# A change to a kernel

A Trainium2 kernel in Tile. Each change is traced through the code before it is run; then its result is given, and at the end why.

## The inputs

The reference program's inputs, by name, type and shape:

~~~text
L0_attn_a_x: float32 [2, 2048, 512]
L0_attn_a_W_rvk: float32 [1536, 512]
L0_attn_a_W_out: float32 [512, 512]
L0_attn_a_time_decay: float32 [512]
L0_attn_a_time_first: float32 [512]
L0_attn_b_in_proj_w: float32 [2048, 512]
L0_attn_b_conv_w: float32 [1024, 1, 4]
L0_attn_b_conv_b: float32 [1024]
L0_attn_b_x_proj_w: float32 [160, 1024]
L0_attn_b_dt_proj_w: float32 [1024, 128]
L0_attn_b_dt_proj_b: float32 [1024]
L0_attn_b_A_log: float32 [1024, 16]
L0_attn_b_D_param: float32 [1024]
L0_attn_b_out_proj_w: float32 [512, 1024]
L0_ffn_lut: float32 [16]
L0_ffn_gate_idx: int32 [1376, 512]
L0_ffn_up_idx: int32 [1376, 512]
L0_ffn_down_idx: int32 [512, 1376]
~~~

## The kernel

This version passes the check below.

~~~python
from contextlib import ExitStack
import concourse.bass as bass
import concourse.tile as tile
from concourse import mybir
from concourse.masks import make_identity
from concourse._compat import with_exitstack
F32 = mybir.dt.float32
I32 = mybir.dt.int32
AF = mybir.ActivationFunctionType
ALU = mybir.AluOpType
PSUM = bass.MemoryType.PSUM
DRAM = bass.MemoryType.DRAM
P = 128
NTOK = 4096
SEQ = 2048
C = 512
KC = C // P
FF = 1376
NF = (FF + P - 1) // P
NLUT = 16
DI = 1024
ND = DI // P
NS = 16
RK = 128
KCONV = 4
EPS = 1e-5
TA = 512
TB = 256
SLOTS = 32
NQ = NS // 4
TINY = 1e27
HUGE = 1e30
def rows(i):
    return min(P, FF - i * P)
class Line:
    def __init__(self):
        self.items = []
    def at(self, t, fn, *args):
        self.items.append((t, len(self.items), fn, args))
    def emit(self):
        for _, _, fn, args in sorted(self.items, key=lambda item: item[:2]):
            fn(*args)
@with_exitstack
def block_kernel(ctx: ExitStack, tc: tile.TileContext, a: dict, out: bass.AP):
    nc = tc.nc
    V, S, G, PE = nc.vector, nc.scalar, nc.gpsimd, nc.tensor
    const = ctx.enter_context(tc.tile_pool(name="const", bufs=1))
    dram = ctx.enter_context(tc.tile_pool(name="dram", bufs=1, space=DRAM))
    ident = const.tile([P, P], F32, name="ident")
    make_identity(nc, ident)
    mhalf = const.tile([P, 4], F32, name="mhalf")
    G.memset(mhalf, -0.5)
    lut = const.tile([P, NLUT], F32, name="lut")
    nc.sync.dma_start(lut, a["lut"].partition_broadcast(P))
    wff = [dram.tile([P, 3 * C], F32, name=f"wff{i}") for i in range(NF)]
    x1d = [dram.tile([TA, C], F32, name=f"x1d{i}") for i in range(NTOK // TA)]
    def layernorm_T(xt, n, xnT, small, new_xn, trp):
        st = small.tile([P, n, 6], F32, tag="st", name="st")
        mv = small.tile([P, n, 2], F32, tag="mv", name="mv")
        rs = small.tile([P, n, 1], F32, tag="rs", name="rs")
        for j in range(n):
            V.bn_stats(st[:, j, :], xt(j))
            V.bn_aggr(mv[:, j, :], st[:, j, :])
        G.tensor_scalar(rs, mv[:, :, 1:2], EPS, None, ALU.add)
        G.tensor_tensor(rs[:, :, 0], rs[:, :, 0], mhalf[:, :n], ALU.pow)
        for j in range(n):
            xn = new_xn()
            V.tensor_scalar(xn, xt(j), mv[:, j, 0:1], rs[:, j, :], ALU.subtract, ALU.mult)
            tr = trp.tile([P, KC, P], F32, tag="mm", name="tr")
            for k in range(KC):
                PE.transpose(tr[:, k, :], xn[:, k * P : (k + 1) * P], ident)
            S.copy(xnT[:, :, j * P : (j + 1) * P], tr)
    with ExitStack() as pa:
        wpool = pa.enter_context(tc.tile_pool(name="a_w", bufs=1))
        xp = pa.enter_context(tc.tile_pool(name="a_x", bufs=2))
        xnp = pa.enter_context(tc.tile_pool(name="a_xn", bufs=2))
        small = pa.enter_context(tc.tile_pool(name="a_small", bufs=2))
        carp = pa.enter_context(tc.tile_pool(name="a_car", bufs=2))
        wk = pa.enter_context(tc.tile_pool(name="a_wk", bufs=11))
        lp = pa.enter_context(tc.tile_pool(name="a_lut", bufs=1))
        mmp = pa.enter_context(tc.tile_pool(name="a_mm", bufs=5, space=PSUM))
        lkp = pa.enter_context(tc.tile_pool(name="a_lk", bufs=3, space=PSUM))
        wcol = wpool.tile([P, KC], F32, name="wcol")
        ucol = wpool.tile([P, KC], F32, name="ucol")
        nc.sync.dma_start(wcol, a["time_decay"])
        nc.sync.dma_start(ucol, a["time_first"])
        S.activation(wcol, wcol, AF.Exp)
        V.tensor_scalar(wcol, wcol, -1.0, None, ALU.mult)
        wu = wpool.tile([P, KC], F32, name="wu")
        nwu = wpool.tile([P, KC], F32, name="nwu")
        V.tensor_tensor(wu, wcol, ucol, ALU.add)
        V.tensor_scalar(nwu, wu, -1.0, None, ALU.mult)
        wrvk = wpool.tile([P, KC, 3 * C], F32, name="wrvk")
        wout = wpool.tile([P, KC, C], F32, name="wout")
        def load_x(i):
            xt = xp.tile([P, TA // P, C], F32, tag="x", name="x")
            nc.sync.dma_start(
                xt, a["x"][i * TA : (i + 1) * TA, :].rearrange("(j p) c -> p j c", p=P)
            )
            return xt
        first = load_x(0)
        for k in range(KC):
            nc.sync.dma_start(wrvk[:, k, :], a["w_rvk"][k * P : (k + 1) * P, :])
        nc.sync.dma_start(wout, a["w_out"].rearrange("(k p) d -> p k d", p=P))
        poly = wpool.tile([P, NLUT], I32, name="poly")
        V.tensor_copy(poly, lut.bitcast(I32))
        for k in range(4):
            half = poly.rearrange("p (a t b) -> p a t b", t=2, b=1 << k)
            V.tensor_tensor(half[:, :, 1, :], half[:, :, 1, :], half[:, :, 0, :], ALU.bitwise_xor)
        def lookup(i):
            def it(name, bufs=1):
                return lp.tile([P, 3 * C], I32, tag=name, name=name, bufs=bufs)
            ix = it("ix", 2)
            nc.sync.dma_start(ix, a["idx"][i])
            m = [it(f"m{k}") for k in range(4)]
            for k in range(4):
                V.tensor_scalar(m[k], ix, 31 - k, 31, ALU.logical_shift_left,
                                ALU.arith_shift_right)
            m01 = it("m01")
            V.tensor_tensor(m01, m[0], m[1], ALU.bitwise_and)
            def low(to, hi):
                c = [poly[:, 4 * hi + i : 4 * hi + i + 1] for i in range(4)]
                V.tensor_scalar(to, m[0], c[1], c[0], ALU.bitwise_and, ALU.bitwise_xor)
                V.scalar_tensor_tensor(to, m[1], c[2], to, ALU.bitwise_and, ALU.bitwise_xor)
                V.scalar_tensor_tensor(to, m01, c[3], to, ALU.bitwise_and, ALU.bitwise_xor)
            g, t = it("g"), it("t", 2)
            low(t, 3)
            V.tensor_tensor(t, t, m[2], ALU.bitwise_and)
            low(g, 2)
            V.tensor_tensor(t, t, g, ALU.bitwise_xor)
            V.tensor_tensor(t, t, m[3], ALU.bitwise_and)
            low(g, 1)
            V.tensor_tensor(g, g, m[2], ALU.bitwise_and)
            V.tensor_tensor(t, t, g, ALU.bitwise_xor)
            low(g, 0)
            V.tensor_tensor(t, t, g, ALU.bitwise_xor)
            nc.sync.dma_start(wff[i], t.bitcast(F32))
        BF16 = mybir.dt.bfloat16
        rest = wpool.tile([P, NLUT], F32, name="rest")
        wide = wpool.tile([P, NLUT], F32, name="wide")
        V.tensor_copy(rest, lut)
        pieces = wpool.tile([P, 3, NLUT, P], BF16, name="pieces")
        for q in range(3):
            piece = wpool.tile([P, NLUT], BF16, name=f"piece{q}")
            V.tensor_copy(piece, rest)
            V.tensor_copy(wide, piece)
            V.tensor_tensor(rest, rest, wide, ALU.subtract)
            for j in range(NLUT):
                S.activation(pieces[:, q, j, :], ident, AF.Copy, scale=wide[:, j : j + 1])
        def lookup_pe(i):
            ix = lp.tile([P, 3 * C], I32, tag="ix", name="ix", bufs=2)
            nc.sync.dma_start(ix, a["idx"][i])
            ixb = lp.tile([P, 3 * C], BF16, tag="ixb", name="ixb", bufs=1)
            S.copy(ixb, ix)
            w = [lkp.tile([P, C], F32, tag="lk", name="lk") for _ in range(3)]
            for j in range(NLUT):
                one = lp.tile([P, 3 * C], BF16, tag="one", name="one", bufs=3)
                V.tensor_scalar(one, ixb, float(j), None, ALU.is_equal)
                for q in range(3):
                    for b in range(3):
                        PE.matmul(w[b], lhsT=pieces[:, q, j, :], rhs=one[:, b * C : (b + 1) * C],
                                  start=(j == 0 and q == 0), stop=(j == NLUT - 1 and q == 2))
            t = lp.tile([P, 3 * C], I32, tag="t", name="t", bufs=2)
            for b in range(3):
                S.copy(t.bitcast(F32)[:, b * C : (b + 1) * C], w[b])
            nc.sync.dma_start(wff[i], t.bitcast(F32))
        nchunk = NTOK // TA
        car = None
        for ci in range(nchunk):
            xt = first if ci == 0 else load_x(ci)
            xnT = xp.tile([P, KC, TA], F32, tag="xnT", name="xnT")
            layernorm_T(lambda j: xt[:, j, :], TA // P, xnT, small,
                        lambda: xnp.tile([P, C], F32, tag="xn", name="xn"), mmp)
            yT = xp.tile([P, KC, TA], F32, tag="yT", name="yT", bufs=1)
            for c in range(KC):
                def proj(which):
                    ps = mmp.tile([P, TA], F32, tag="mm", name="ps")
                    lo = which * C + c * P
                    for k in range(KC):
                        PE.matmul(ps, lhsT=wrvk[:, k, lo : lo + P], rhs=xnT[:, k, :],
                                  start=(k == 0), stop=(k == KC - 1))
                    return ps
                def t(name):
                    return wk.tile([P, TA], F32, tag="wk", name=name)
                k_ps, r_ps, v_ps = proj(2), proj(0), proj(1)
                w1 = wcol[:, c : c + 1]
                er = t("er")
                S.activation(er, r_ps, AF.Exp, scale=-1.0)
                st3 = wk.tile([P, 3, TA + 1], F32, tag="opq", name="opq", bufs=2)
                o, pp, qq = (st3[:, d, :] for d in range(3))
                if ci % (SEQ // TA) == 0:
                    V.memset(o[:, 0:1], -1e38)
                    V.memset(pp[:, 0:1], 0.0)
                    V.memset(qq[:, 0:1], 0.0)
                else:
                    S.copy(st3[:, :, 0], car[:, :, c])
                if c == 0:
                    nxt = carp.tile([P, 3, KC], F32, tag="car", name="car")
                old, new = slice(0, TA), slice(1, TA + 1)
                V.tensor_tensor_scan(o[:, new], w1.to_broadcast([P, TA]), k_ps, o[:, 0:1],
                                     ALU.add, ALU.max)
                e = t("e")
                V.scalar_tensor_tensor(e, o[:, old], w1, k_ps, ALU.add, ALU.subtract)
                a2, aa = (mmp.tile([P, TA], F32, tag="mm", name=n) for n in ("a2", "aa"))
                b2, bb, aaS = t("b2"), t("bb"), t("aaS")
                S.activation(b2, e, AF.Relu)
                S.activation(b2, b2, AF.Exp, scale=-1.0)
                S.activation(a2, e, AF.Relu, scale=-1.0)
                S.activation(a2, a2, AF.Exp, scale=-1.0)
                S.activation(bb, e, AF.Relu, bias=nwu[:, c : c + 1])
                S.activation(bb, bb, AF.Exp, scale=-1.0)
                S.activation(aaS, e, AF.Relu, bias=wu[:, c : c + 1], scale=-1.0)
                S.activation(aaS, aaS, AF.Exp, scale=-1.0)
                S.copy(aa, aaS)
                bv, vb = t("bv"), t("vb")
                V.tensor_tensor(bv, b2, v_ps, ALU.mult)
                V.tensor_tensor(vb, bb, v_ps, ALU.mult)
                V.tensor_tensor_scan(pp[:, new], a2, bv, pp[:, 0:1], ALU.mult, ALU.add)
                V.tensor_tensor_scan(qq[:, new], a2, b2, qq[:, 0:1], ALU.mult, ALU.add)
                S.copy(nxt[:, :, c], st3[:, :, TA])
                G.tensor_tensor(aaS, aaS, pp[:, old], ALU.mult)
                G.tensor_tensor(vb, aaS, vb, ALU.add)
                V.tensor_tensor(aa, aa, qq[:, old], ALU.mult)
                V.tensor_tensor(aa, aa, bb, ALU.add)
                V.scalar_tensor_tensor(aa, er, 1.0, aa, ALU.add, ALU.mult)
                V.reciprocal(aa, aa)
                V.tensor_tensor(yT[:, c, :], vb, aa, ALU.mult)
            car = nxt
            for j in range(TA // P):
                po = mmp.tile([P, C], F32, tag="mm", name="po")
                for k in range(KC):
                    PE.matmul(po, lhsT=yT[:, k, j * P : (j + 1) * P], rhs=wout[:, k, :],
                              start=(k == 0), stop=(k == KC - 1))
                V.tensor_tensor(xt[:, j, :], xt[:, j, :], po, ALU.add)
            nc.sync.dma_start(x1d[ci].rearrange("(j p) c -> p j c", p=P), xt)
            for i in range(NF * ci // nchunk, NF * (ci + 1) // nchunk):
                (lookup_pe if i % 2 else lookup)(i)
    with ExitStack() as pb:
        NWS, LEAD = 18, 8.0
        wpool = pb.enter_context(tc.tile_pool(name="b_w", bufs=1))
        xp = pb.enter_context(tc.tile_pool(name="b_x", bufs=8))
        wsp = pb.enter_context(tc.tile_pool(name="b_ws", bufs=NWS))
        tp = pb.enter_context(tc.tile_pool(name="b_T", bufs=4))
        hp = pb.enter_context(tc.tile_pool(name="b_h", bufs=7))
        up = pb.enter_context(tc.tile_pool(name="b_u", bufs=2))
        dp = pb.enter_context(tc.tile_pool(name="b_d", bufs=2))
        dbp = pb.enter_context(tc.tile_pool(name="b_db", bufs=6))
        accp = pb.enter_context(tc.tile_pool(name="b_acc", bufs=10))
        bcp = pb.enter_context(tc.tile_pool(name="b_bc", bufs=2))
        sgp = pb.enter_context(tc.tile_pool(name="b_sg", bufs=3))
        wk = pb.enter_context(tc.tile_pool(name="b_wk", bufs=2))
        small = pb.enter_context(tc.tile_pool(name="b_small", bufs=2))
        bcd_p = pb.enter_context(tc.tile_pool(name="b_bcd", bufs=2, space=DRAM))
        mmp = pb.enter_context(tc.tile_pool(name="b_mm", bufs=5, space=PSUM))
        dap = pb.enter_context(tc.tile_pool(name="b_dA", bufs=3, space=PSUM))
        cw = wpool.tile([P, ND, KCONV], F32, name="cw")
        cb = wpool.tile([P, ND], F32, name="cb")
        dtb = wpool.tile([P, ND], F32, name="dtb")
        dcol = wpool.tile([P, ND], F32, name="dcol")
        acol = wpool.tile([P, ND, NS], F32, name="acol")
        for tl, nm in ((cw, "conv_w"), (cb, "conv_b"), (dtb, "dt_b"), (dcol, "D"), (acol, "A_log")):
            nc.sync.dma_start(tl, a[nm])
        S.activation(acol, acol, AF.Exp)
        V.tensor_scalar(acol, acol, -1.0, -1.0 / TINY, ALU.mult, ALU.min)
        hst = wpool.tile([P, ND, NS], F32, name="hst")
        h0 = wpool.tile([P, ND, NS], F32, name="h0")
        G.memset(hst, 0.0)
        cst = wpool.tile([P, ND, KCONV - 1], F32, name="cst")
        wxp = wpool.tile([P, ND, RK + 2 * NS], F32, name="wxp")
        wdt = wpool.tile([P, DI], F32, name="wdt")
        nc.sync.dma_start(wxp, a["x_proj"].rearrange("(k p) d -> p k d", p=P))
        nc.sync.dma_start(wdt, a["dt_proj"])
        nchunk = NTOK // TB
        NJ = TB // P
        AT = dict(total=0.33, y=0.8, decay=1.21, grow=2.09, fold=1.06, gates=(2.16, 2.45, 25.66,
                  27.84), front=(5.83, 5.99, 7.39, 7.89), f2=(8.76, 8.77, 12.81, 14.35, 15.01,
                  16.17), f1=(21.25, 21.73, 22.74, 24.29, 28.1, 26.05), f2d=16.73, f1d=29.27,
                  x=10.88, step0=20.93, step1=9.71, step=2.01, exp=0.09, log=1.5, fix=1.99, du=2.95,
                  carry=3.37, zero=4.03, proj=1.94, frontln=2.97, f2ln=5.36, f1ln=18.5, store=23.2,
                  taps=1.25, conv=0.16, unit=1.77, add=0.71, silu=-0.26, hT=0.34, scale=0.37,
                  turn=1.08, gsilu=0.28)
        line = Line()
        xs = {}
        def mm(name="ps"):
            return mmp.tile([P, 2, TB], F32, tag="mm", name=name)
        class Stream:
            def __init__(self):
                self.wanted = []
            def piece(self, first, last, src):
                box = {}
                self.wanted.append((first, len(self.wanted), last, src, box))
                return box
            def lay(self):
                self.wanted.sort(key=lambda p: p[:2])
                free = []
                for n, (first, _, last, src, box) in enumerate(self.wanted):
                    t = first - LEAD
                    if n >= NWS:
                        t = max(t, max(free[: n - NWS + 1]) + 0.001)
                    assert t < first, (n, t, first)
                    free.append(last)
                    line.at(t, self.load, src, box)
            def load(self, src, box):
                box["w"] = wsp.tile([P, C], F32, tag="w", name="w")
                nc.sync.dma_start(box["w"], src)
        stream = Stream()
        def load_x(ci):
            xs[ci] = []
            for j in range(NJ):
                x1 = xp.tile([P, C], F32, tag="x", name="x")
                r = (ci * TB + j * P) % TA
                nc.sync.dma_start(x1, x1d[(ci * TB + j * P) // TA][r : r + P, :])
                xs[ci].append(x1)
        def store_x(ci):
            for j in range(NJ):
                r = ci * TB + j * P
                nc.sync.dma_start(out[r : r + P, :], xs[ci][j])
            del xs[ci]
        def ln(t, ci, box):
            def stats():
                box["xnT"] = tp.tile([P, KC, TB], F32, tag="xnT", name="xnT")
                st = small.tile([P, NJ, 6], F32, tag="st", name="st")
                mv = small.tile([P, NJ, 2], F32, tag="mv", name="mv")
                rs = small.tile([P, NJ, 1], F32, tag="rs", name="rs")
                for j in range(NJ):
                    V.bn_stats(st[:, j, :], xs[ci][j])
                    V.bn_aggr(mv[:, j, :], st[:, j, :])
                G.tensor_scalar(rs, mv[:, :, 1:2], EPS, None, ALU.add)
                G.tensor_tensor(rs[:, :, 0], rs[:, :, 0], mhalf[:, :NJ], ALU.pow)
                nrs = small.tile([P, NJ, 1], F32, tag="nrs", name="nrs")
                G.tensor_scalar(nrs, rs, -1.0, None, ALU.mult)
                box["mv"], box["rs"], box["nrs"] = mv, rs, nrs
            def scale(j):
                box["xn", j] = wk.tile([P, C], F32, tag="xn", name="xn")
                nm = small.tile([P, 1], F32, tag=f"nm{j}", name="nm")
                S.activation(nm, box["mv"][:, j, 0:1], AF.Copy, scale=box["nrs"][:, j, :])
                S.activation(box["xn", j], xs[ci][j], AF.Identity, bias=nm, scale=box["rs"][:, j, :])
            def turn(j):
                tr = mmp.tile([P, KC, P], F32, tag="mm", name="tr")
                for k in range(KC):
                    PE.transpose(tr[:, k, :], box["xn", j][:, k * P : (k + 1) * P], ident)
                S.copy(box["xnT"][:, :, j * P : (j + 1) * P], tr)
            line.at(t, stats)
            for j in range(NJ):
                line.at(t + AT["scale"] + 0.1 * j, scale, j)
                line.at(t + AT["turn"] + 0.1 * j, turn, j)
        def residual(t, dt, ci, n, lhsT, src):
            po = []
            w = [stream.piece(t + dt * i, t + dt * i + 0.01, src(i)) for i in range(n)]
            def first():
                for j in range(NJ):
                    po.append(mmp.tile([P, C], F32, tag="mm", name="po"))
            def one(i):
                lw = lhsT(i)
                m = lw.shape[0]
                for j in range(NJ):
                    PE.matmul(po[j], lhsT=lw[:, j * P : (j + 1) * P], rhs=w[i]["w"][:m],
                              start=(i == 0), stop=(i == n - 1))
            def add(j):
                V.tensor_tensor(xs[ci][j], xs[ci][j], po[j], ALU.add)
            line.at(t, first)
            for i in range(n):
                line.at(t + dt * i + 0.005, one, i)
            for j in range(NJ):
                line.at(t + dt * n + AT["add"] + 0.15 * j, add, j)
        def feed_forward(t_ln, times, td, dtd, ci):
            box, hT, ps = {}, {}, {}
            ln(t_ln, ci, box)
            def product(w, m, to):
                w = w["w"].rearrange("p (k f) -> p k f", k=KC)
                for k in range(KC):
                    PE.matmul(to[:m], lhsT=w[:, k, :m], rhs=box["xnT"][:, k, :],
                              start=(k == 0), stop=(k == KC - 1))
            def half(i, j, w):
                if i + 1 < NF:
                    ps[i, j] = mm("pgu"[j : j + 2])
                    for n in range(2):
                        product(w[n], P, ps[i, j][:, n, :])
                else:
                    if j == 0:
                        ps[i, 0] = ps[i, 1] = mm()
                    product(w[0], rows(i), ps[i, j][:, j, :])
            def gate(i):
                h = hp.tile([P, 2, TB], F32, tag="hT", name="hT")
                hT[i], hT[i + 1] = h[: rows(i), 0, :], h[:, 1, :]
                if i + 1 < NF:
                    S.activation(h, ps[i, 0], AF.Silu)
                else:
                    m = rows(i)
                    S.activation(h[:m, 0, :], ps[i, 0][:m, 0, :], AF.Silu)
                ps[i, "h"] = h
            def close(i):
                h = ps[i, "h"]
                if i + 1 < NF:
                    V.tensor_tensor(h, h, ps[i, 1], ALU.mult)
                else:
                    m = rows(i)
                    V.tensor_tensor(h[:m, 0, :], h[:m, 0, :], ps[i, 0][:m, 1, :], ALU.mult)
            for i, ti in zip(range(0, NF, 2), times):
                d = 0.65 if i + 1 < NF else 0.3
                for j in range(2):
                    tj = ti + d * j
                    w = [stream.piece(tj, tj + 0.01, wff[i + n][:, j * C : (j + 1) * C])
                         for n in range(min(2, NF - i))]
                    line.at(tj + 0.005, half, i, j, w)
                line.at(ti + d + AT["silu"], gate, i)
                line.at(ti + 2 * d + AT["hT"], close, i)
            residual(td, dtd, ci, NF, lambda i: hT[i], lambda i: wff[i][:, 2 * C :])
        def front(t_ln, times, tx, ci, box):
            ln(t_ln, ci, box)
            xin, ps = {}, {}
            def product(cp, w):
                ps[cp] = mm()
                for j in range(2):
                    wj = w[j]["w"].rearrange("p (k f) -> p k f", k=KC)
                    for k in range(KC):
                        PE.matmul(ps[cp][:, j, :], lhsT=wj[:, k, :], rhs=box["xnT"][:, k, :],
                                  start=(k == 0), stop=(k == KC - 1))
            def copy(cp):
                two = slice(2 * cp, 2 * cp + 2)
                x = xin[cp] = wk.tile([P, 2, TB + KCONV - 1], F32, tag="xin", name="xin")
                if ci % (SEQ // TB) == 0:
                    G.memset(x[:, :, : KCONV - 1], 0.0)
                else:
                    S.copy(x[:, :, : KCONV - 1], cst[:, two, :])
                S.copy(x[:, :, KCONV - 1 :], ps[cp])
                S.copy(cst[:, two, :], x[:, :, TB:])
                for j in range(2):
                    c = 2 * cp + j
                    S.activation(ps[cp][:, j, :], ps[cp][:, j, :], AF.Identity,
                                 bias=cb[:, c : c + 1], scale=cw[:, c, KCONV - 1 : KCONV])
            def taps(cp, j):
                c = 2 * cp + j
                for i in range(KCONV - 1):
                    V.scalar_tensor_tensor(ps[cp][:, j, :], xin[cp][:, j, i : i + TB],
                                           cw[:, c, i : i + 1], ps[cp][:, j, :], ALU.mult, ALU.add)
            def unit(cp):
                if cp == 0:
                    box["u"] = up.tile([P, ND, TB], F32, tag="u", name="u")
                S.activation(box["u"][:, 2 * cp : 2 * cp + 2, :], ps[cp], AF.Silu)
            for cp, tp_ in enumerate(times):
                w = [stream.piece(tp_, tp_ + 0.01, a["in_proj"][2 * cp + j]) for j in range(2)]
                line.at(tp_ + 0.005, product, cp, w)
                line.at(tp_ + AT["conv"], copy, cp)
                for j in range(2):
                    line.at(tp_ + AT["taps"] + 0.35 * j, taps, cp, j)
                line.at(tp_ + AT["unit"], unit, cp)
            def x_product():
                p2 = mm()
                for j, (lo, m) in enumerate(((0, RK), (RK, 2 * NS))):
                    for c in range(ND):
                        PE.matmul(p2[:m, j, :], lhsT=wxp[:, c, lo : lo + m], rhs=box["u"][:, c, :],
                                  start=(c == 0), stop=(c == ND - 1))
                bcs = wk.tile([2 * NS, TB], F32, tag="bcs", name="bcs", bufs=1)
                S.copy(bcs, p2[: 2 * NS, 1, :])
                box["dtl"] = wk.tile([P, TB], F32, tag="dtl", name="dtl")
                S.copy(box["dtl"], p2[:, 0, :])
                box["bcd"] = bcd_p.tile([2 * NS, TB], F32, tag="bcd", name="bcd")
                nc.sync.dma_start(box["bcd"], bcs)
            line.at(tx, x_product)
        def step_size(t, box, half):
            ps, w1, lt = {}, {}, {}
            def product(q):
                if q == 0:
                    box["dl", half] = dp.tile([P, 4, TB], F32, tag="dl", name="dl")
                    box["du", half] = dp.tile([P, 4, TB], F32, tag="du", name="du")
                dl = box["dl", half]
                ps[q] = mm()
                for j in range(2):
                    c = 4 * half + 2 * q + j
                    PE.matmul(ps[q][:, j, :], lhsT=wdt[:, c * P : (c + 1) * P], rhs=box["dtl"],
                              start=True, stop=True)
                for j in range(2):
                    c = 4 * half + 2 * q + j
                    S.activation(dl[:, 2 * q + j, :], ps[q][:, j, :], AF.Relu, bias=dtb[:, c : c + 1])
                    S.activation(ps[q][:, j, :], ps[q][:, j, :], AF.Abs, bias=dtb[:, c : c + 1])
            def grow(q):
                S.activation(ps[q], ps[q], AF.Exp, scale=-1.0)
                w1[q] = wk.tile([P, 2, TB], F32, tag="w1", name="w1")
                S.activation(w1[q], ps[q], AF.Identity, bias=1.0)
            def log(q):
                lt[q] = wk.tile([P, 2, TB], F32, tag="lt", name="lt")
                S.activation(lt[q], w1[q], AF.Ln)
            def correct(q):
                V.scalar_tensor_tensor(ps[q], w1[q], 1.0, ps[q], ALU.subtract, ALU.subtract)
                V.tensor_tensor(lt[q], lt[q], ps[q], ALU.subtract)
            def close(q):
                two = slice(2 * q, 2 * q + 2)
                dl, du = box["dl", half], box["du", half]
                G.tensor_tensor(dl[:, two, :], dl[:, two, :], lt[q], ALU.add)
                G.tensor_tensor(du[:, two, :], dl[:, two, :],
                                box["u"][:, 4 * half + 2 * q : 4 * half + 2 * q + 2, :], ALU.mult)
            def carry(q):
                for j in range(2):
                    c = 4 * half + 2 * q + j
                    S.activation(h0[:, c, :], acol[:, c, :], AF.Exp,
                                 scale=box["dl", half][:, 2 * q + j, 0:1])
            def cut(q):
                c = 4 * half + 2 * q
                G.tensor_tensor(h0[:, c : c + 2, :], h0[:, c : c + 2, :], hst[:, c : c + 2, :], ALU.mult)
                G.memset(box["dl", half][:, 2 * q : 2 * q + 2, 0:1], HUGE)
            for q in range(2):
                tq = t + AT["step"] * q
                line.at(tq, product, q)
                line.at(tq + AT["exp"], grow, q)
                line.at(tq + AT["log"], log, q)
                line.at(tq + AT["fix"], correct, q)
                line.at(tq + AT["du"], close, q)
                line.at(tq + AT["carry"], carry, q)
                line.at(tq + AT["zero"], cut, q)
        def scan(t, gates, ci, box):
            y, sg, bs, cs, db, wi, acc = {}, {}, {}, {}, {}, {}, {}
            def load(half, q):
                for w, to in ((0, bs), (1, cs)):
                    b = to[half, q] = bcp.tile([P, 4, TB], F32, tag=f"bc{w}", name=f"bc{w}")
                    r = w * NS + 4 * q
                    nc.sync.dma_start(b, box["bcd"][r : r + 4, :].partition_broadcast(P))
            def gate(cp, w):
                ps = mm()
                for j in range(2):
                    wj = w[j]["w"].rearrange("p (k f) -> p k f", k=KC)
                    for k in range(KC):
                        PE.matmul(ps[:, j, :], lhsT=wj[:, k, :], rhs=box["xnT"][:, k, :],
                                  start=(k == 0), stop=(k == KC - 1))
                wi[cp] = ps
            def unit(cp):
                sg[cp] = sgp.tile([P, 2, TB], F32, tag="sg", name="sg")
                S.activation(sg[cp], wi[cp], AF.Silu)
            def grow(half, q, c4):
                d = db[half, q, c4] = dbp.tile([P, 4, TB], F32, tag="db", name="db")
                G.tensor_tensor(d, box["du", half][:, c4, :].unsqueeze(1).to_broadcast([P, 4, TB]),
                                bs[half, q], ALU.mult)
                if ci % (SEQ // TB):
                    G.tensor_tensor(d[:, :, 0], d[:, :, 0],
                                    h0[:, 4 * half + c4, 4 * q : 4 * q + 4], ALU.add)
            def decay(half, q, c4, m):
                h = db[half, q, c4, m] = dap.tile([P, 2, TB], F32, tag="dA", name="h")
                for n in range(2):
                    col = 4 * q + 2 * m + n
                    S.activation(h[:, n, :], box["dl", half][:, c4, :], AF.Exp,
                                 scale=acol[:, 4 * half + c4, col : col + 1])
            def run(half, q, c4, m):
                h, d = db[half, q, c4, m], db[half, q, c4]
                two = slice(2 * m, 2 * m + 2)
                def flat(x):
                    return x.rearrange("p n t -> p (n t)")
                V.tensor_tensor_scan(flat(h), flat(h), flat(d[:, two, :]), 0.0, ALU.mult, ALU.add)
                V.tensor_tensor(d[:, two, :], h, cs[half, q][:, two, :], ALU.mult)
                c, col = 4 * half + c4, 4 * q + 2 * m
                V.tensor_copy(hst[:, c, col : col + 2], h[:, :, TB - 1])
            def fold(half, q, c4):
                d, k = db[half, q, c4], (half, q // 2, c4)
                G.tensor_tensor(d[:, 0:2, :], d[:, 0:2, :], d[:, 2:4, :], ALU.add)
                if q % 2 == 0:
                    acc[k] = accp.tile([P, TB], F32, tag="acc", name="acc")
                else:
                    G.tensor_tensor(d[:, 0, :], d[:, 0, :], acc[k], ALU.add)
                G.tensor_tensor(acc[k], d[:, 0, :], d[:, 1, :], ALU.add)
            def total(half, cp):
                y[cp] = mm("y")
                for j in range(2):
                    for n in range(2):
                        PE.matmul(y[cp][:, j, :], lhsT=ident, rhs=acc[half, n, 2 * cp + j - 4 * half],
                                  start=(n == 0), stop=(n == 1))
            def close(cp):
                for j in range(2):
                    c = 2 * cp + j
                    V.scalar_tensor_tensor(y[cp][:, j, :], box["u"][:, c, :], dcol[:, c : c + 1],
                                           y[cp][:, j, :], ALU.mult, ALU.add)
                V.tensor_tensor(box["u"][:, 2 * cp : 2 * cp + 2, :], sg[cp], y[cp], ALU.mult)
            for half in range(2):
                th = t + half * SLOTS / 2
                for cp in (2 * half, 2 * half + 1):
                    tg = gates[cp]
                    w = [stream.piece(tg, tg + 0.01, a["in_proj"][ND + 2 * cp + j]) for j in range(2)]
                    line.at(tg + 0.005, gate, cp, w)
                    line.at(tg + AT["gsilu"], unit, cp)
                    line.at(th + SLOTS / 2 + AT["total"] + 2.0 * (cp % 2), total, half, cp)
                    line.at(th + SLOTS / 2 + AT["y"] + 2.0 * (cp % 2), close, cp)
                for q in range(NQ):
                    line.at(th + 4 * q - 4.0, load, half, q)
                    for c4 in range(4):
                        s, k = th + 4 * q + c4, (half, q, c4)
                        line.at(s - AT["grow"], grow, *k)
                        for m in range(2):
                            line.at(s - AT["decay"] + 0.5 * m, decay, *k, m)
                            line.at(s + 0.5 * m, run, *k, m)
                        line.at(s + AT["fold"], fold, *k)
        def project(t, dt, ci, box):
            residual(t, dt, ci, ND, lambda c: box["u"][:, c, :],
                     lambda c: a["out_proj"][c * P : (c + 1) * P, :])
        boxes = {}
        for w in range(-2, nchunk + 1):
            t = SLOTS * w
            if 0 <= w < nchunk:
                scan(t, [t + g - 3.0 * (w == 0 and g < 5) for g in AT["gates"]], w, boxes[w])
                step_size(t + (AT["step1"] if w > 0 else -6.0), boxes[w], 1)
            if w > 0:
                project(t + AT["proj"], 0.32, w - 1, boxes[w - 1])
                feed_forward(t + AT["f2ln"], [t + f for f in AT["f2"]], t + AT["f2d"], 0.33, w - 1)
                line.at(t + AT["store"], store_x, w - 1)
            if w == 0:
                line.at(t - 1.0, load_x, 1)
                feed_forward(t - 0.5, [t + 1.2 + 1.31 * i for i in range(6)], t + 8.4, 0.33, 1)
            if -1 <= w < nchunk - 1:
                boxes[w + 1] = {}
                late = 8.7 if w == 0 else 0.0
                front(t + AT["frontln"] + 1.15 * late, [t + f + late for f in AT["front"]], t + AT["x"] + late, w + 1,
                      boxes[w + 1])
                step_size(t + AT["step0"], boxes[w + 1], 0)
            if w != -1 and w + 2 < nchunk:
                line.at(t + 18.0, load_x, w + 2)
                feed_forward(t + AT["f1ln"], [t + f for f in AT["f1"]], t + AT["f1d"], 0.33, w + 2)
        stream.lay()
        with tc.manual_schedule():
            line.emit()
def kernel(**inputs):
    import numpy as np
    import concourse.bacc as bacc
    from concourse.bass_utils import run_bass_kernel_spmd
    def get(name):
        return np.asarray(inputs[name])
    def slices(v, n):
        v = np.pad(v, ((0, 0), (0, n * P - v.shape[1])))
        v = v.reshape(v.shape[0] // P, P, n, P).transpose(2, 1, 0, 3)
        return v.reshape(n, P, -1)
    def cols(v):
        v = v.reshape(v.shape[0] // P, P, *v.shape[1:])
        return np.swapaxes(v, 0, 1)
    x = get("L0_attn_a_x")
    arrays = {
        "x": x.reshape(NTOK, C),
        "w_rvk": get("L0_attn_a_W_rvk").T,
        "w_out": get("L0_attn_a_W_out").T,
        "time_decay": cols(get("L0_attn_a_time_decay")),
        "time_first": cols(get("L0_attn_a_time_first")),
        "in_proj": slices(get("L0_attn_b_in_proj_w").T, 2 * ND),
        "conv_w": cols(get("L0_attn_b_conv_w").reshape(DI, KCONV)),
        "conv_b": cols(get("L0_attn_b_conv_b")),
        "x_proj": get("L0_attn_b_x_proj_w").T,
        "dt_proj": get("L0_attn_b_dt_proj_w").T,
        "dt_b": cols(get("L0_attn_b_dt_proj_b")),
        "A_log": cols(get("L0_attn_b_A_log")),
        "D": cols(get("L0_attn_b_D_param")),
        "out_proj": get("L0_attn_b_out_proj_w").T,
        "lut": get("L0_ffn_lut").reshape(1, NLUT),
        "idx": np.concatenate(
            [slices(get("L0_ffn_gate_idx").T, NF), slices(get("L0_ffn_up_idx").T, NF),
             np.pad(get("L0_ffn_down_idx").T, ((0, NF * P - FF), (0, 0))).reshape(NF, P, C)],
            axis=2,
        ),
    }
    nc = bacc.Bacc("TRN2", target_bir_lowering=False, num_devices=1)
    given, args = {}, {}
    for name, v in arrays.items():
        v = np.ascontiguousarray(v)
        given[f"in_{name}"] = v
        args[name] = nc.dram_tensor(
            f"in_{name}", v.shape, mybir.dt.from_np(v.dtype), kind="ExternalInput"
        ).ap()
    out = nc.dram_tensor("out_x", (NTOK, C), F32, kind="ExternalOutput").ap()
    with tile.TileContext(nc) as tc:
        block_kernel(tc, args, out)
    r = run_bass_kernel_spmd(nc, [given], core_ids=[0])
    return r.results[0]["out_x"].reshape(x.shape)
~~~

## The check

Each version is built for the chip and then run in the instruction-level simulator with its race detector on. The run must end, and the outputs must be finite and agree with the reference within bounds. A version can fail by a data race, a semaphore race, a deadlock, NaN or inf, wrong values, a read of memory that it has not written, or a refusal by the build. The simulator fills memory that was never written with NaN and refuses most reads of bytes that still belong to an earlier tile. Tile gives a tile its slot at its first write; tiles of one tag take their slots in the order in which the code first writes them, while other ready work may be reordered; a deadlock over slots is found when the kernel is built. The race detector takes semaphore waits and drains, with what follows from them, as order. Queue order serves between TensorE's matmuls and transposes, except in the row-tile case below; on another engine it does not order a compute instruction's write after an earlier compute instruction's read, whatever the distance. It also counts as data races, when nothing orders them, two engines on one PSUM bank and 32-partition quadrant, reads included; two matmuls from different row tiles of one tiling mode into one bank and quadrant; and two Pool instructions in which different Q7 cores both read or both write the same 16 partitions, the cores being counted from each operand's start partition. A wait on an engine's compute instruction covers its earlier compute instructions. Most reads of SBUF or PSUM bytes last written under another tensor's name are refused, padding included.

## Change 1, to the kernel above

~~~diff
--- before.py
+++ after.py
@@ -110,14 +110,15 @@
         def lookup(i):
             def it(name, bufs=1):
                 return lp.tile([P, 3 * C], I32, tag=name, name=name, bufs=bufs)
-            ix = it("ix", 2)
+            ix = it("m3")
             nc.sync.dma_start(ix, a["idx"][i])
-            m = [it(f"m{k}") for k in range(4)]
+            m = [it(f"m{k}") for k in range(3)] + [ix]
             for k in range(4):
                 V.tensor_scalar(m[k], ix, 31 - k, 31, ALU.logical_shift_left,
                                 ALU.arith_shift_right)
             m01 = it("m01")
             V.tensor_tensor(m01, m[0], m[1], ALU.bitwise_and)
+            yield
             def low(to, hi):
                 c = [poly[:, 4 * hi + i : 4 * hi + i + 1] for i in range(4)]
                 V.tensor_scalar(to, m[0], c[1], c[0], ALU.bitwise_and, ALU.bitwise_xor)
@@ -125,13 +126,16 @@
                 V.scalar_tensor_tensor(to, m01, c[3], to, ALU.bitwise_and, ALU.bitwise_xor)
             g, t = it("g"), it("t", 2)
             low(t, 3)
+            yield
             V.tensor_tensor(t, t, m[2], ALU.bitwise_and)
             low(g, 2)
             V.tensor_tensor(t, t, g, ALU.bitwise_xor)
+            yield
             V.tensor_tensor(t, t, m[3], ALU.bitwise_and)
             low(g, 1)
             V.tensor_tensor(g, g, m[2], ALU.bitwise_and)
             V.tensor_tensor(t, t, g, ALU.bitwise_xor)
+            yield
             low(g, 0)
             V.tensor_tensor(t, t, g, ALU.bitwise_xor)
             nc.sync.dma_start(wff[i], t.bitcast(F32))
@@ -160,10 +164,60 @@
                     for b in range(3):
                         PE.matmul(w[b], lhsT=pieces[:, q, j, :], rhs=one[:, b * C : (b + 1) * C],
                                   start=(j == 0 and q == 0), stop=(j == NLUT - 1 and q == 2))
+                yield
             t = lp.tile([P, 3 * C], I32, tag="t", name="t", bufs=2)
             for b in range(3):
                 S.copy(t.bitcast(F32)[:, b * C : (b + 1) * C], w[b])
             nc.sync.dma_start(wff[i], t.bitcast(F32))
+        def feed_forward():
+            nj = TB // P
+            x1 = x1d[0][:TB, :].rearrange("(j p) c -> p j c", p=P)
+            xt = lp.tile([P, nj, C], F32, tag="fx", name="fx")
+            nc.sync.dma_start(xt, x1)
+            xnT = lp.tile([P, KC, TB], F32, tag="fT", name="fT")
+            layernorm_T(lambda j: xt[:, j, :], nj, xnT, small,
+                        lambda: xnp.tile([P, C], F32, tag="xn", name="xn"), mmp)
+            yield
+            po = [lkp.tile([P, C], F32, tag="lk", name="po") for _ in range(nj)]
+            last = None
+            def down():
+                i, h, w = last
+                for j in range(nj):
+                    PE.matmul(po[j], lhsT=h[: rows(i), j * P : (j + 1) * P],
+                              rhs=w[: rows(i), 2 * C :], start=(i == 0), stop=(i == NF - 1))
+            for i in range(NF):
+                w = lp.tile([P, 3 * C], I32, tag="ix", name="w", bufs=2).bitcast(F32)
+                nc.sync.dma_start(w, wff[i])
+                gu = lkp.tile([P, 2, TB], F32, tag="lk", name="gu")
+                for d in range(2):
+                    wd = w[:, d * C : (d + 1) * C].rearrange("p (k f) -> p k f", k=KC)
+                    for k in range(KC):
+                        PE.matmul(gu[: rows(i), d, :], lhsT=wd[:, k, : rows(i)], rhs=xnT[:, k, :],
+                                  start=(k == 0), stop=(k == KC - 1))
+                if last:
+                    down()
+                yield
+                h = lp.tile([P, TB], F32, tag="fh", name="fh", bufs=2)
+                S.activation(h[: rows(i)], gu[: rows(i), 0, :], AF.Silu)
+                V.tensor_tensor(h[: rows(i)], h[: rows(i)], gu[: rows(i), 1, :], ALU.mult)
+                last = i, h, w
+            down()
+            for j in range(nj):
+                V.tensor_tensor(xt[:, j, :], xt[:, j, :], po[j], ALU.add)
+            nc.sync.dma_start(x1, xt)
+        def each(how, part):
+            for i in part:
+                yield from how(i)
+        lots = [(each(lookup, range(0, NF, 2)), 30, 0, 27), (each(lookup_pe, range(1, NF, 2)), 80, 0, 28),
+                (feed_forward(), NF + 1, 28, 31)]
+        def put(block):
+            for steps, n, lo, hi in lots:
+                if lo <= block < hi:
+                    for _ in range(n * (block - lo) // (hi - lo), n * (block + 1 - lo) // (hi - lo)):
+                        next(steps, None)
+                if block == hi - 1:
+                    for _ in steps:
+                        pass
         nchunk = NTOK // TA
         car = None
         for ci in range(nchunk):
@@ -225,6 +279,7 @@
                 V.scalar_tensor_tensor(aa, er, 1.0, aa, ALU.add, ALU.mult)
                 V.reciprocal(aa, aa)
                 V.tensor_tensor(yT[:, c, :], vb, aa, ALU.mult)
+                put(KC * ci + c)
             car = nxt
             for j in range(TA // P):
                 po = mmp.tile([P, C], F32, tag="mm", name="po")
@@ -233,8 +288,6 @@
                               start=(k == 0), stop=(k == KC - 1))
                 V.tensor_tensor(xt[:, j, :], xt[:, j, :], po, ALU.add)
             nc.sync.dma_start(x1d[ci].rearrange("(j p) c -> p j c", p=P), xt)
-            for i in range(NF * ci // nchunk, NF * (ci + 1) // nchunk):
-                (lookup_pe if i % 2 else lookup)(i)
     with ExitStack() as pb:
         NWS, LEAD = 18, 8.0
         wpool = pb.enter_context(tc.tile_pool(name="b_w", bufs=1))
@@ -272,13 +325,14 @@
         nc.sync.dma_start(wdt, a["dt_proj"])
         nchunk = NTOK // TB
         NJ = TB // P
-        AT = dict(total=0.33, y=0.8, decay=1.21, grow=2.09, fold=1.06, gates=(2.16, 2.45, 25.66,
-                  27.84), front=(5.83, 5.99, 7.39, 7.89), f2=(8.76, 8.77, 12.81, 14.35, 15.01,
-                  16.17), f1=(21.25, 21.73, 22.74, 24.29, 28.1, 26.05), f2d=16.73, f1d=29.27,
-                  x=10.88, step0=20.93, step1=9.71, step=2.01, exp=0.09, log=1.5, fix=1.99, du=2.95,
-                  carry=3.37, zero=4.03, proj=1.94, frontln=2.97, f2ln=5.36, f1ln=18.5, store=23.2,
-                  taps=1.25, conv=0.16, unit=1.77, add=0.71, silu=-0.26, hT=0.34, scale=0.37,
-                  turn=1.08, gsilu=0.28)
+        AT = dict(total=0.58, y=1.67, decay=1.09, grow=1.25, fold=1.93, gates=(2.07, 1.19, 25.83,
+                  26.85), front=(6.04, 6.11, 7.33, 8.18), f2=(8.81, 8.91, 12.93, 14.4, 13.97,
+                  16.55), f1=(22.47, 22.31, 24.21, 24.31, 28.89, 25.72), f2d=16.01, f1d=29.85,
+                  x=11.11, step0=20.77, step1=9.53, step=2.63, exp=0.71, log=1.17, fix=2.1, du=3.04,
+                  carry=3.37, zero=4.23, proj=2.47, frontln=2.31, f2ln=5.98, f1ln=19.4, store=34.24,
+                  taps=1.09, conv=0.29, unit=1.61, add=0.63, silu=-0.26, hT=0.43, scale=0.12,
+                  turn=0.83, g1ln=-3.28, g1=-0.84, g1s=1.52, late=8.73, step1a=-3.54, ahead=10.51,
+                  spread=2.78, gsilu=0.36)
         line = Line()
         xs = {}
         def mm(name="ps"):
@@ -344,9 +398,9 @@
             for j in range(NJ):
                 line.at(t + AT["scale"] + 0.1 * j, scale, j)
                 line.at(t + AT["turn"] + 0.1 * j, turn, j)
-        def residual(t, dt, ci, n, lhsT, src):
-            po = []
-            w = [stream.piece(t + dt * i, t + dt * i + 0.01, src(i)) for i in range(n)]
+        def residual(times, ci, lhsT, src):
+            po, n = [], len(times)
+            w = [stream.piece(t, t + 0.01, src(i)) for i, t in enumerate(times)]
             def first():
                 for j in range(NJ):
                     po.append(mmp.tile([P, C], F32, tag="mm", name="po"))
@@ -358,11 +412,11 @@
                               start=(i == 0), stop=(i == n - 1))
             def add(j):
                 V.tensor_tensor(xs[ci][j], xs[ci][j], po[j], ALU.add)
-            line.at(t, first)
-            for i in range(n):
-                line.at(t + dt * i + 0.005, one, i)
+            line.at(times[0], first)
+            for i, t in enumerate(times):
+                line.at(t + 0.005, one, i)
             for j in range(NJ):
-                line.at(t + dt * n + AT["add"] + 0.15 * j, add, j)
+                line.at(times[-1] + 0.3 + AT["add"] + 0.15 * j, add, j)
         def feed_forward(t_ln, times, td, dtd, ci):
             box, hT, ps = {}, {}, {}
             ln(t_ln, ci, box)
@@ -405,7 +459,7 @@
                     line.at(tj + 0.005, half, i, j, w)
                 line.at(ti + d + AT["silu"], gate, i)
                 line.at(ti + 2 * d + AT["hT"], close, i)
-            residual(td, dtd, ci, NF, lambda i: hT[i], lambda i: wff[i][:, 2 * C :])
+            residual([td + dtd * i for i in range(NF)], ci, lambda i: hT[i], lambda i: wff[i][:, 2 * C :])
         def front(t_ln, times, tx, ci, box):
             ln(t_ln, ci, box)
             xin, ps = {}, {}
@@ -549,6 +603,8 @@
                 c, col = 4 * half + c4, 4 * q + 2 * m
                 V.tensor_copy(hst[:, c, col : col + 2], h[:, :, TB - 1])
             def fold(half, q, c4):
+                if ci == nchunk - 1:
+                    return
                 d, k = db[half, q, c4], (half, q // 2, c4)
                 G.tensor_tensor(d[:, 0:2, :], d[:, 0:2, :], d[:, 2:4, :], ALU.add)
                 if q % 2 == 0:
@@ -556,7 +612,17 @@
                 else:
                     G.tensor_tensor(d[:, 0, :], d[:, 0, :], acc[k], ALU.add)
                 G.tensor_tensor(acc[k], d[:, 0, :], d[:, 1, :], ALU.add)
+            def spread(half, q, c4):
+                c = 4 * half + c4
+                if q == 0 and c % 2 == 0:
+                    y[c // 2] = mm("y")
+                for n in range(4):
+                    PE.matmul(y[c // 2][:, c % 2, :], lhsT=ident, rhs=db[half, q, c4][:, n, :],
+                              start=(q == 0 and n == 0 and c % 2 == 0),
+                              stop=(q == NQ - 1 and n == 3 and c % 2 == 1), skip_group_check=True)
             def total(half, cp):
+                if ci == nchunk - 1:
+                    return
                 y[cp] = mm("y")
                 for j in range(2):
                     for n in range(2):
@@ -586,29 +652,36 @@
                             line.at(s - AT["decay"] + 0.5 * m, decay, *k, m)
                             line.at(s + 0.5 * m, run, *k, m)
                         line.at(s + AT["fold"], fold, *k)
-        def project(t, dt, ci, box):
-            residual(t, dt, ci, ND, lambda c: box["u"][:, c, :],
+                        if ci == nchunk - 1:
+                            line.at(s + AT["spread"], spread, *k)
+        def project(times, ci, box):
+            residual(times, ci, lambda c: box["u"][:, c, :],
                      lambda c: a["out_proj"][c * P : (c + 1) * P, :])
         boxes = {}
-        for w in range(-2, nchunk + 1):
+        for w in range(-1, nchunk + 1):
             t = SLOTS * w
             if 0 <= w < nchunk:
                 scan(t, [t + g - 3.0 * (w == 0 and g < 5) for g in AT["gates"]], w, boxes[w])
-                step_size(t + (AT["step1"] if w > 0 else -6.0), boxes[w], 1)
+                step_size(t + (AT["step1"] if w > 0 else AT["step1a"]), boxes[w], 1)
             if w > 0:
-                project(t + AT["proj"], 0.32, w - 1, boxes[w - 1])
+                early = AT["ahead"] if w == nchunk else 0.0
+                project([t + AT["proj"] + 0.32 * i - early * (i < ND // 2) for i in range(ND)], w - 1,
+                        boxes[w - 1])
                 feed_forward(t + AT["f2ln"], [t + f for f in AT["f2"]], t + AT["f2d"], 0.33, w - 1)
                 line.at(t + AT["store"], store_x, w - 1)
             if w == 0:
-                line.at(t - 1.0, load_x, 1)
-                feed_forward(t - 0.5, [t + 1.2 + 1.31 * i for i in range(6)], t + 8.4, 0.33, 1)
+                line.at(t + AT["g1ln"] - 1.0, load_x, 1)
+                feed_forward(t + AT["g1ln"], [t + AT["g1"] + AT["g1s"] * i for i in range(6)],
+                             t + AT["g1"] + 5.5 * AT["g1s"], 0.33, 1)
             if -1 <= w < nchunk - 1:
                 boxes[w + 1] = {}
-                late = 8.7 if w == 0 else 0.0
+                late = AT["late"] if w == 0 else 0.0
                 front(t + AT["frontln"] + 1.15 * late, [t + f + late for f in AT["front"]], t + AT["x"] + late, w + 1,
                       boxes[w + 1])
                 step_size(t + AT["step0"], boxes[w + 1], 0)
-            if w != -1 and w + 2 < nchunk:
+            if w == -1:
+                line.at(t + AT["frontln"] - 3.0, load_x, 0)
+            if w >= 0 and w + 2 < nchunk:
                 line.at(t + 18.0, load_x, w + 2)
                 feed_forward(t + AT["f1ln"], [t + f for f in AT["f1"]], t + AT["f1d"], 0.33, w + 2)
         stream.lay()
~~~

### Trace

1. The hunks in order.
   - `lookup`: `ix` moves to tag `m3`, `m[3]` is that same tile, and yields are added.
   - `lookup_pe`: a yield per `j`.
   - A new generator `feed_forward` uses tags `fx`, `fT`, `fh`, `ix` (lp), `lk` and `mm` (PSUM), and reads and rewrites `x1d[0][:TB]`.
   - `lots`/`put`: generators are advanced per `(ci, c)` block, and the old per-chunk lookup loop goes.
   - `AT`: new times.
   - `residual` takes a list of times.
   - Last chunk: `fold` and `total` return early, and `spread` accumulates in PSUM.
   - Window -2 goes, `load_x(0)` is placed in window -1, and the first four pieces of the last `project` move ahead by 10.51.

2. In-place mask. The loop writes m0, m1, m2 from `ix`, and at k=3 it shifts `ix` onto itself. Is `ix` needed later as an index? No line after the loop reads it except as `m[3]`. The addresses coincide exactly, so the partial-overlap hazard of 2-port modes in the Trainium skill's VectorE page does not arise.

3. Generators. NF=11, so there are 6 lookups with 4 yields each: 24 yields, 30 calls by block 26. There are 5 PE lookups with 16 yields: 80, drained at block 27. `feed_forward` first runs at block 28, so all eleven `wff` tiles have been written before `dma_start(w, wff[i])`. `x1d[0]` was stored in ci=0. It has 12 yields and is drained at block 30, before pool closure.

4. Shared tag `t`, 2 slots. A lookup's `t` lives over about three yields, under 4 blocks. A PE lookup takes about 5.6 blocks and writes, copies and stores its `t` without yielding. At most both slots are used, and no tile waits on a later line of its own tag. `ix` (2) serves PE lookups, then `w`.

5. `lk`, 3 slots in `feed_forward`. First writes: gu0, gu1, then inside `down()` po0 and po1, then gu2. gu0's readers (Silu, mult) are issued in trip 0's tail, so po1 gets its slot. gu2 needs gu1, read in trip 1's tail. w2 needs w0, whose last reader is `down()` in trip 1; h2 likewise needs h0. Trip 10 has 96 rows: h, w and gu are all sliced `[:96]`. The `down()` matmuls contract over 96 written rows. Could gu's d=1 start damage d=0? It clears bits and not data, as the PSUM page states, and d=0 is complete by then. No deadlock.

6. Space in phase A, bytes per partition: const 608; a_w 45,472; a_x 40,960; a_xn 4,096; small 320; car 128; wk 34,880. lp was 73,728 and gains 4,096+4,096+2,048, giving 83,968. Total 210,432 against about 208 KiB. It fits with about 2,400 to spare. PSUM stays at 8 banks.

7. Phase B x tiles, 8 slots. Chunk ci, from chunk 2 on, is loaded at 32ci-46 and stored at 32ci+66.24. At a load, chunks ci-3, ci-2 and ci-1 live: 6+2=8. Exactly full, but legal. Chunk 0 is stored at 66.24, before chunk 4's load at 82.

8. `mm`, 5 slots, steady window. At 1.2: two f1 po, y2, a gate = 4. At 2.6 to 3.7: po×2, y3, a transpose = 4. At 8.92: two front tiles, two f2 = 4. At 9.57: front cp3, two f2, step = 4. At 16.58: po×2, last f2, y = 4. At 25.84: three f1, a gate = 4.

9. `mm` in window 15, with y0 [2.78, 17.67], y1 [4.78, 19.67], y2 [18.78, 33.67], y3 [20.78, 35.67]. At 9.57: y0, y1, two f2, step = 5. At 13.98: y0, y1, step (ends 14.26), two f2 = 5. At 14.63: two y, three f2 = 5. At 16.02: two y, po×2, the f2 tile ending at 16.13 = 5. At 16.56: 5. Early po begins at 23.96, so at 25.84 and 26.86 two y, two po and a gate = 5. Never 6, so no slot waits on a later line.

10. Other pools.
    - dA (3): lifetime 1.09 at spacing 0.5, giving 3.
    - db (6): from s-1.25 to s+2.78, giving 5.
    - acc (10): 4 remain at 17.93; cp1 frees its four at 18.58, before the fourth new one at 20.93.
    - sg (3): at 1.55 cp2, cp3, cp1; cp2 closes at 1.67, before cp0 at 2.43.
    - hT (7): six live, f1 free by next 1.15.
    - xin (2): cp1's taps 7.55, cp2's copy 7.62.
    - u: last project read 4.71, next write 7.65.
    - bc: last read at +3.5, reload at +4.
    - dtl: reload 11.11, last use 12.16, two slots.

11. Data order. f1 adds end at 2.23 and the front layernorm is at 2.31. Chunk 1's adds end at 11.9, its front at 12.35. Project adds end at 5.79, f2 stats at 5.98. Half 1 `cut` is at 13.76 and 16.39, and its `grow` at 14.75 and 16.75. In window 0 the cuts at 0.69 and 3.32 are earlier still. Last fold for cp1 is 16.93, total 18.58. `close` for hT: i=10 at 17.58, `one(10)` at 19.31. Chunk 0's first feed-forward happens once, in phase A, and `load_x(0)` reads the rewritten DRAM rows, a tracked dependence.

12. `spread`. c even, q=0, n=0 starts and clears the bank; c odd's first matmul has no start. Does it add to stale data? Its columns' bits are clear, so it overwrites, and later trips accumulate, as the PSUM page states. PE order keeps the start first. Last spreads are th+15.78 (cp 0) and th+17.78 (cp 1); closes are th+17.67 and th+19.67. The early project reads u columns 0 to 3, closed by 19.67, at 23.96 onward. Columns 4 to 7 are read from 3.75 and 4.39, after closes at 1.67 and 3.67. The 16 summed states match the fold.

13. Stream. Each piece's last use is first+0.01, so the load wait on the eighteenth previous piece stays below `first`; sorting includes the advanced pieces.

14. Weighing. Every pool, tightest ones included, holds its count. The riskiest new access is `spread` with one start per two accumulations. It is closed by `start=(q == 0 and n == 0 and c % 2 == 0)` on the bank's first matmul. The five-slot `mm` peak in window 15 is next. The forecast is a pass.

Verdict before the run: it passes the check (chance of passing: 88 in 100).

### Result

The version passed the check. It also gave the right result on a Trainium2 chip.

## Why change 1 passed

A near version deadlocked:

~~~text
DeadlockException: Deadlock detected!
Tile ixb_324 (needed by I-325, InstTensorCopy from kernel.py::158) is waiting for a slot of tag 'ixb' (without tag= or offset=, a tile's tag is its name) of pool 'a_lut' (bufs=1); all of that tag's slots are held by ixb_306.
Tile ix_1536 (needed by I-1537, InstDMACopy from kernel.py::156) is waiting for a slot of tag 'ix' (without tag= or offset=, a tile's tag is its name) of pool 'a_lut' (bufs=2); all of that tag's slots are held by ix_322, ix_896.
If the tiles on a line above must be live at the same time, raise bufs= for their tag or give some of them another tag.
  line 716, in kernel: with tile.TileContext(nc) as tc:
~~~

From that version to this one (the hunks that bear on the fault; 7 others are left out):

~~~diff
--- before.py
+++ after.py
@@ -206,7 +206,9 @@
                 V.tensor_tensor(xt[:, j, :], xt[:, j, :], po[j], ALU.add)
             nc.sync.dma_start(x1, xt)
-        lots = [(lookup, range(0, NF, 2), 5, 0, 27), (lookup_pe, range(1, NF, 2), 16, 0, 28)]
-        lots = [((s for i in part for s in how(i)), n * len(part), lo, hi) for how, part, n, lo, hi in lots]
-        lots.append((feed_forward(), NF + 1, 28, 31))
+        def each(how, part):
+            for i in part:
+                yield from how(i)
+        lots = [(each(lookup, range(0, NF, 2)), 30, 0, 27), (each(lookup_pe, range(1, NF, 2)), 80, 0, 28),
+                (feed_forward(), NF + 1, 28, 31)]
         def put(block):
             for steps, n, lo, hi in lots:
~~~

The easiest place to break is the one-slot tag `ixb` in `lookup_pe`. Every call writes it with `S.copy(ixb, ix)`, and it is read by `V.tensor_scalar(one, ixb, ...)` across sixteen yields. Two live `lookup_pe` generators therefore cannot share it.

The near version built its lots as `((s for i in part for s in how(i)), ...) for how, part, n, lo, hi in lots`. Python evaluates a generator's outermost iterable, `part`, at once, but looks up `how` when the generator runs. By then the comprehension has ended with `how` equal to `lookup_pe`. The even lot ran `lookup_pe` too, and `put` interleaved both.

The message fits. `ixb_324` waits at the tensor copy for a slot held by `ixb_306`, and plain `lookup` has no `ixb`. Likely `ixb_306` is the even lot's, since that lot is advanced first. Its last reads come blocks later, behind work that needs the stalled copy. The `ix` line shows the same crowding at `lookup_pe`'s DMA.

In this version `each(how, part)` binds `how` as an argument. The even lot runs `lookup`, and the odd lot finishes one call before starting the next. The deciding rule is Python scoping, from the code; the slot rule comes from the message. The feed-forward starts only at block 28, after both lots are drained.

The trace in hindsight. The forecast was right. Steps 3 and 4 carried the phase A verdict: 24 yields against 30 calls, 80 yields against 80, feed-forward at block 28. They took it as given that each lot runs its own function, and never tested `how`'s binding or the single `ixb` slot, the very place where the near version broke. Step 6 recounts to 210,432 bytes, leaving about 2,400. Steps 7 to 10 recount to full pools at 8 `x` tiles and 5 `mm` tiles. Step 12's single start per bank agrees with the PSUM page. Left open were the `mm` counts of window 0, with its late front and chunk 1 feed-forward; the pass settles those and the slot counts. The chip run also bears out the spread sums.

To carry over. When straight-line calls become interleaved generators, check which function each generator looks up when it runs, and whether two live copies would meet on a tag with one slot. A function argument binds at the call; a name inside a generator expression's body does not.
